# A change to a kernel

A Trainium2 kernel in raw Bass. Each change is traced through the code before it is run; then its result is given, and at the end why.

## The inputs

From the reference program:

~~~python
kernel_name = 'mk_flamingo_gated_d1_seqx_r2_9a6f6f'
~~~

The reference program's inputs, by name, type and shape:

~~~text
x: float32 [4, 1024, 1024]
ctx_1024: float32 [4, 1024, 512]
g_xattn: float32 [1]
g_ffn: float32 [1]
L0_xattn_in_proj_w: float32 [1024, 512]
L0_xattn_conv_w: float32 [1024, 1, 4]
L0_xattn_conv_b: float32 [1024]
L0_xattn_x_proj_w: float32 [64, 1024]
L0_xattn_dt_proj_w: float32 [1024, 32]
L0_xattn_dt_proj_b: float32 [1024]
L0_xattn_A_log: float32 [1024, 16]
L0_xattn_D: float32 [1024]
L0_ffn_router_w: float32 [1024, 16]
L0_ffn_router_b: float32 [16]
L0_ffn_expert_w: float32 [1024, 1024]
L0_ffn_expert_b: float32 [1024]
~~~

## The kernel

This version passes the check below. Parts that the changes do not touch are left out, as marked.

~~~python
from contextlib import ExitStack
import numpy as np
import concourse.bass as bass
from concourse import mybir
ALU = mybir.AluOpType
ACT = mybir.ActivationFunctionType
AX = mybir.AxisListType
F32 = mybir.dt.float32
U32 = mybir.dt.uint32
BF16 = mybir.dt.bfloat16
P = 128
B, L, D = 4, 1024, 1024
DM = 512
KC = DM // P
E = D // P
NS = 16
R = 32
TAPS = 4
HB = 2
T = L // HB
TT = T // P
NC = B * HB
NX = 16
TOPK = B * L // NX
EPS = 1e-5
GN = 2
GQ = NS // GN
G = E * GQ
QN = 2
QG = NS // QN
NQ = 4
QW = NS // NQ
NG = E * QG
NU = E * NS
NST = 8
NDB = 3
BITS = 30
HALO = TAPS - 1
# ... lines 39 to 47 left out
POOL_GROUPS = [g for g in range(NG) if g % QG in (1, 4, 7)]
DVE_GROUPS = [g for g in range(NG) if g not in POOL_GROUPS]
# ... lines 50 to 59 left out
LN2_SLOT = [82 + 16 * t for t in range(TT)]
SQ_SLOT = [s + 1 for s in LN2_SLOT]
RS_SLOT = [s + 2 for s in LN2_SLOT]
XF_SLOT = [s + 5 for s in LN2_SLOT]
# ... lines 64 to 66 left out
LGA_SLOT = [s + 2 for s in LG_SLOT]
SMI_SLOT, EXP_SLOT, SMO_SLOT, ST_SLOT = [LG_SLOT[-1] + 4], [LG_SLOT[-1] + 6], [LG_SLOT[-1] + 8], [LG_SLOT[-1] + 10]
# ... lines 69 to 77 stand in the diff
    tasks = [(j, k) for j, k in at([s + late_by for s in IN_SLOT], g, h) if k > 1]
    if h == 0:
        tasks += [(j, 1) for j, s in enumerate(IN_FIRST) if s + late_by == g - G]
    return tasks
def n(h, K, k):
    return min(h * K + k, NC * K)
def wait(eng, sem, value):
    if value > 0:
        eng.wait_ge(sem, value)
def n_made(groups, h, g):
    return n(h, len(groups), sum(k <= g for k in groups))
def bank_of(h, k):
    return (h * NU + k) % NDB
def mamba_moe(nc, x, ctxT, g_xattn, g_ffn, winT, conv_w, conv_b, xpT, dtpT, dt_b, a_log, dvec,
              router_w, router_b, expert_w, expert_b, consts, row_masks, out):
    with ExitStack() as ctx:
        def sb(name, shape, dt=F32):
            return ctx.enter_context(nc.sbuf_tensor(name, shape, dt))
        def bank(name):
            return ctx.enter_context(nc.psum_tensor(name, [P, 512], F32))
        def sem(name):
            return ctx.enter_context(nc.semaphore(name))
# ... lines 100 to 106 stand in the diff
        cb = sb("cb", [P, E])
        dtb = sb("dtb", [P, E])
        an = sb("an", [P, E * NS])
        dv = sb("dv", [P, E])
        rw = sb("rw", [P, E, NX])
        rb = sb("rb", [1, NX])
        one = sb("one", [1, P])
# ... lines 114 to 116 left out
        ident = con[:]
# ... lines 118 to 121 left out
        ctx_sb = sb("ctx_sb", [P, KC, T])
        xt = sb("xt", [P, TT, D // 2])
        sz = sb("sz", [P, E // 2, T])
        halo = sb("halo", [P, E, HALO])
        halw = [sb(f"halw{i}", [P, E, HALO - i]) for i in range(HALO)]
# ... lines 127 to 133 stand in the diff
        carry = sb("carry", [P, E, NS])
        xr = [sb(f"xr{i}", [P, D]) for i in range(2)]
        xfT = sb("xfT", [P, NPIECE, E // 2, P])
        wk = sb("wk", [P, NRING, T])
        stg = sb("stg", [P, T])
# ... lines 139 to 152 left out
        lg = sb("lg", [P, TT, NX])
# ... lines 154 to 157 left out
        small = sb("small", [P, 16])
        bits = sb("bits", [P, 4], U32)
        bbc = sb("bbc", [P, NS, T])
        cbc = sb("cbc", [P, NS, T])
        pairs += [sb(f"states{i}", [P, 2 * QN, T]) for i in range(2, NST // 2)]
        states = [t[:, QN * i:QN * (i + 1), :] for t in pairs for i in range(2)]
        pDec = [bank(f"pDec{i}") for i in range(NDB)]
        pU = bank("pU")
        pY = bank("pY")
        pA = bank("pA")
        pD = bank("pD")
        pM = bank("pM")
# ... lines 170 to 182 left out
        s_x2w = sem("x2_written")
# ... lines 184 to 187 left out
        s_ns = sem("states_summed")
        s_szp = sem("gate_turned")
        s_szs = sem("turned_gate_on_chip")
        s_xfp = sem("xf_transposed")
        s_lgm = sem("logits_done")
        s_lga = sem("logits_on_chip")
        s_xin = sem("xin_ready")
        s_u = sem("u_ready")
        s_low = sem("xproj_on_chip")
        s_sp = sem("step_size_ready")
# ... lines 198 to 203 stand in the diff
        s_hw = sem("halo_products")
        s_hal = sem("halo_added")
        s_bmd = sem("input_ready_dve")
        s_bmp = sem("input_ready_pool")
        s_scan = sem("scan_done")
# ... lines 209 to 211 left out
        s_skip = sem("skip_added")
# ... lines 213 to 219 left out
        s_rs2 = sem("ln2_rstd")
# ... lines 221 to 223 left out
        s_sto = sem("scores_ready")
        s_dt = sem("dt_ready")
        s_dcp = sem("dtu_in_psum")
        s_hc = sem("states_times_c")
# ... lines 228 to 233 stand in the diff
        s_mask = sem("masks_in")
        s_big = sem("expert_bias_in")
        s_wk = [sem(f"expert_ring{i}_in") for i in range(NRING)]
        s_wres = sem("expert_weights_in")
        s_moe = sem("product_steps")
        s_pe = sem("product_on_chip")
        s_pw = sem("product_written")
        s_ld = [sem(f"tile{i}_back") for i in range(NSLOT)]
# ... lines 242 to 247 stand in the diff
        def spread(t2):
            return t2[:].rearrange("p (a t) -> p a t", a=1).broadcast_to([P, QN, T])
        def tiles_of(t):
            return [t[:, 2 * i:2 * i + 2, :].rearrange("p s t -> p (s t)") for i in range(t.shape[1] // 2)]
        stage = [x for t in (bbc, *pairs, cbc, sz) for x in tiles_of(t)]
        stage += tiles_of(xt) + [xr[0][:], xr[1][:]] + tiles_of(wk)
# ... lines 254 to 256 left out
        def eT(e):
            return slice(e * P, (e + 1) * P)
        ebias = steps[:].rearrange("p a t -> p (a t)")
        masks = pairs[1][:, 3, :][:, 0:2 * P + NC]
        same_expert = masks[:, 0:P]
        earlier = masks[:, P:2 * P]
# ... lines 263 to 271 stand in the diff
        def _(sp):
            def w(dst, src):
                sp.dma_start(dst, src).then_inc(s_w, 16)
# ... lines 275 to 277 left out
            def load_win(h, j):
                wait(sp, s_in, n(h, E, j - 1))
                sp.dma_start(win[j % 2][:], winT[j]).then_inc(s_win[j % 2], 16)
            def store_x2(h, part):
                if h < NC - 1:
                    wait(sp, s_x2, n(h, E, (part + 1) * (E // 2)))
                    sp.dma_start(x2_dram[h, :, :, part * 512:(part + 1) * 512], xt[:]).then_inc(s_x2w, 16)
# ... lines 285 to 298 left out
            def load_x(h, part):
# ... lines 300 to 303 left out
                else:
                    wait(sp, s_x2w, n(h, 32, 16 * part))
                sp.dma_start(x_last[part if h == NC - 1 else 0][:], x[h].rearrange("(t p) d -> p t d", p=P)[
                    :, :, part * 512:(part + 1) * 512]).then_inc(s_x, 16)
            def load_xr(h, t):
                if h == NC - 1:
                    return
                if t == 0:
                    wait(sp, s_x2w, n(h, 32, 32))
                else:
# ... lines 314 to 320 stand in the diff
                    wait(sp, s_moe, c - NRING + 1)
                    sp.dma_start(wk[:, c % NRING, :], expert_w[k * P:(k + 1) * P, hh * 512:(hh + 1) * 512]) \
                        .then_inc(s_wk[c % NRING], 16)
            def store_unit(h, i):
                if h < NC - 1:
                    wait(sp, s_pe, n(h, 2 * TT, i + 1))
                    sp.dma_start(prod_dram[h, :, i // 2, i % 2 * 512:(i % 2 + 1) * 512], stg[:]).then_inc(s_pw, 16)
# ... lines 328 to 335 left out
            def load_b(h, q):
                wait(sp, s_scan, n(h - 1, NU, NS * (E - 1) + QW * q + QN + 1))
# ... lines 338 to 354 left out
            def side(h, g):
# ... lines 356 to 376 left out
                for i, k in at(UW_SLOT, g, h):
                    store_unit(k, i)
                for i, k in at(STB_SLOT, g, h):
                    store_bc(k)
                for i, k in at(LB_SLOT, g, h):
# ... lines 382 to 389 stand in the diff
            w(con[:], consts)
            for dst, src in ((cw, conv_w), (cb, conv_b), (dtb, dt_b), (dv, dvec), (xp, xpT), (al, a_log),
                             (rw, router_w)):
                w(dst if dst is al else dst[:], src)
            w(rb[:], router_b.rearrange("(a s) -> a s", a=1))
# ... lines 395 to 414 left out
            for h in range(NC):
                half(h)
            sp.wait_ge(s_bmd, n(NC, len(DVE_GROUPS), 0))
# ... lines 418 to 425 stand in the diff
                sp.dma_start(pr[i], prod_dram[h, :, t, :]).then_inc(s_ld[i], 16)
                sp.dma_start(x2b[i], x2_dram[h, :, t, :]).then_inc(s_ld[i], 16)
            sp.wait_ge(s_hc, n(NC, NP, 0))
            sp.wait_ge(s_ns, n(NC, NG, 0))
            sp.wait_ge(s_szp, n(NC, E, 0))
# ... lines 431 to 449 stand in the diff
                wait(pe, s_szs, gates)
# ... lines 451 to 456 left out
                for part in range(KC):
                    mm = pe.matmul(pA[:], win[j % 2][:, part, :], ctx_sb[:, part, :],
                                   start=(part == 0), stop=(part == KC - 1))
                mm.then_inc(s_in, 1)
            def xproj(h, part, gates):
                wait(pe, s_szs, gates)
                if part % 2 == 0:
                    wait(pe, s_u, n(h - 1, 2, part // 2 + 1))
                for e in range(part * 2, part * 2 + 2):
                    mm = pe.matmul(pA[0:2 * R, :], xp[:, e, :], u[h % 2][:, e, :], start=(e == 0), stop=(e == E - 1))
# ... lines 467 to 473 left out
            def sum_states(h, g):
                e, q = divmod(g, QG)
                wait(pe, s_hc, n(h, NP, g // 2 + 1))
                if q == 0:
                    wait(pe, s_x2, n(h, E, e))
                    wait(pe, s_diag, n(h, E, e + 1))
                    for t in range(TT):
                        mm = pe.matmul(pY[:, eT(t)], u[h % 2][:, e, eT(t)], ddiag[:], start=(t == 0), stop=False)
                    mm.then_inc(s_skip, 1)
                for i in range(QN):
                    for t in range(TT):
                        mm = pe.matmul(pY[:, eT(t)], states[g % NST][:, i, eT(t)], ident, start=False,
                                       stop=(q == QG - 1 and i == QN - 1 and t == TT - 1), is_transpose=True)
                mm.then_inc(s_ns, 1)
            def turn_gate(h, e, taps, lows):
# ... lines 489 to 491 left out
                wait(pe, s_szs, n(h, E, e))
                for t in range(TT):
                    mm = pe.transpose(pA[:, eT(t)], sz[:, e % (E // 2), eT(t)], ident)
# ... lines 495 to 513 stand in the diff
                wait(pe, s_sp, steps_read)
                pe.matmul(pD[:, 0:NX], one[:], rb[:], start=True, stop=False)
                for f in range(2):
                    piece = piece_of(h, 2 * t + f)
                    for k in range(4):
# ... lines 519 to 540 stand in the diff
                return i, k
            def side(h, g):
# ... lines 543 to 548 left out
                for e, k in at(DTP_SLOT, g, h):
                    f, kf = latest(XFP_SLOT, g)
                    wait(pe, s_xfT, n(h - kf, 2 * TT, f + 1))
# ... lines 552 to 558 left out
            def late(h, g):
                for i, k in at(SUM_SLOT, g, h):
                    sum_states(k, i)
                for e, k in at(SZT_SLOT, g, h):
                    turn_gate(k, e, taps_before(h, g), n(k, 1, 2 if SZT_SLOT[e] > XP_SLOT[0] + G else 1))
# ... lines 564 to 567 left out
                for f, k in at(XFP_SLOT, g, h):
# ... lines 569 to 578 stand in the diff
                pe.wait_ge(s_wf[j], 16)
                for part in range(KC):
                    mm = pe.matmul(pIn[j][:], win_first[j][:, part, :], ctx_sb[:, part, :],
                                   start=(part == 0), stop=(part == KC - 1))
                mm.then_inc(s_in, 1)
            pe.wait_ge(s_w, 16 * NW)
            pe.wait_ge(s_c, 6)
            for e in range(E):
                pe.wait_ge(s_uf, e + 1)
                mm = pe.matmul(pIn[0][0:2 * R, :], xp[:, e, :], u[0][:, e, :], start=(e == 0), stop=(e == E - 1))
# ... lines 589 to 610 stand in the diff
            pe.wait_ge(s_sel, 8)
# ... lines 612 to 617 stand in the diff
                wait(act, s_in, n(h, E, j + 1))
                wait(act, s_skip, n(h - 2, E, j + 1))
                if h % HB == 0:
                    nc.scalar.copy(halo[:, j, :], bank[:, T - HALO:T])
                nc.scalar.activation(u[h % 2][:, j, :], bank[:], ACT.Identity, bias=cb[:, j:j + 1],
                                     scale=cw[:, j, HALO:HALO + 1]).then_inc(s_xin, 1)
# ... lines 624 to 629 left out
            def low(h, bank=pA):
# ... lines 631 to 633 left out
                nc.scalar.activation(xpr[:], bank[0:2 * R, :], ACT.Copy, scale=csc[0:2 * R, 2:3]).then_inc(s_low, 1)
# ... lines 635 to 654 left out
            def gate_out(h, e):
# ... lines 656 to 659 left out
                nc.scalar.copy(szT[(e + 1) % 2][:], pA[:]).then_inc(s_szs, 1)
            def row_mean(h, t):
                k = n(h, 3 * TT, 3 * t)
                wait(act, s_xr[t % 2], n(h, 16 * TT // 2, 16 * (t // 2 + 1)))
                nc.scalar.activation(unread[:], xr[t % 2][:], ACT.Copy, accum_out=sums[:, 0, t:t + 1]).then_inc(s_bn, 1)
                act.wait_ge(s_bn, k + 1)
                nc.scalar.activation(nm2[:, t:t + 1], sums[:, 0, t:t + 1], ACT.Copy, scale=-1.0 / D).then_inc(s_bn, 1)
            def row_variance(h, t):
                act.wait_ge(s_bn, n(h, 3 * TT, 3 * t) + 2)
                nc.scalar.activation(unread[:], xr[t % 2][:], ACT.Square, bias=nm2[:, t:t + 1],
                                     accum_out=sums[:, 1, t:t + 1]).then_inc(s_sq, 1)
                act.wait_ge(s_sq, n(h, TT, t + 1))
                nc.scalar.activation(ve2[:, t:t + 1], sums[:, 1, t:t + 1], ACT.Copy, scale=1.0 / D,
                                     bias=EPS).then_inc(s_bn, 1)
# ... lines 674 to 680 stand in the diff
                                                 bias=bias, scale=scale)
                else:
                    z = nc.scalar.activation(xr[t % 2][:], xr[t % 2][:], ACT.Identity, bias=bias, scale=scale)
# ... lines 684 to 711 stand in the diff
                for e in range(2 * part, 2 * part + 2):
                    gate = sz[:, e % (E // 2), :]
                    nc.scalar.activation(gate, gate, ACT.Silu, bias=ln1[:, h // HB, 1, e:e + 1],
                                         scale=ln1[:, h // HB, 0, e:e + 1]).then_inc(s_sz, 1)
            def logits_out(h, t):
                wait(act, s_lgm, n(h, TT, t + 1))
                if t == 0:
                    wait(act, s_sto, n(h, 1, 0))
                nc.scalar.copy(lg[:, t, :], pD[:, 0:NX]).then_inc(s_lga, 1)
            def router_exp(h):
                wait(act, s_sm, n(h, 3, 1))
                for t in range(TT):
                    z = nc.scalar.activation(lg[:, t, :], lg[:, t, :], ACT.Exp, bias=mx[:, t:t + 1])
                z.then_inc(s_ex, 1)
            def scores(h):
                wait(act, s_sm, n(h, 3, 3))
                for t in range(TT):
                    z = nc.scalar.activation(S_tok[:, t, h, :], lg[:, t, :], ACT.Copy, scale=rc[:, t:t + 1])
                z.then_inc(s_sto, 1)
            def late(h, g):
# ... lines 732 to 737 left out
                for t, k in at(XF_SLOT, g, h):
                    norm_x2(k, t)
                for t, k in at(LN2_SLOT, g, h):
# ... lines 741 to 745 left out
                for _, k in at(EXP_SLOT, g, h):
                    router_exp(k)
# ... lines 748 to 757 stand in the diff
                        diagonal(k, e)
                    for j, k in at_in(XIN_AT, h, g):
                        xin_ready(k, j)
                    for _, k in at(LOW_SLOT, g, h):
                        low(k)
                    for e, k in at(DCP_SLOT, g, h):
                        dtu_copy(k, e)
                    late(h, g)
                    steps_due = at(SP_SLOT, g, h)
                    silus = at(SILU_SLOT, g, h)
                    gates = at(SZ_SLOT, g, h)
                    for e, k in steps_due:
                        softplus(k, e)
                    for part, k in silus:
                        silu_u(k, part)
                    for part, k in gates:
                        gate_silu(k, part)
                    if steps_due or silus or gates:
                        nc.scalar.preload_act_table_set(EXP)
# ... lines 777 to 789 left out
            low(0, pIn[0])
# ... lines 791 to 806 stand in the diff
                if i == 0:
# ... lines 808 to 810 left out
                dst = u[h % 2][:, j, HALO - i:T]
                nc.vector.scalar_tensor_tensor(out=dst, in0=bank[:, 0:T - HALO + i], scalar=cw[:, j, i:i + 1], in1=dst,
                                               op0=ALU.mult, op1=ALU.add).then_inc(s_cv, 1)
            def times_b(h, g):
                e, q = divmod(g, QG)
# ... lines 816 to 818 left out
                wait(dve, s_ns, n(h, NG, g - NST + 1))
                nc.vector.tensor_tensor(states[g % NST], spread(pU), bbc[:, QN * q:QN * (q + 1), :], ALU.mult) \
                    .then_inc(s_bmd, 1)
# ... lines 822 to 860 left out
            def ln1_variance(rows, pairs):
                dve.wait_ge(s_ln1, 2 * pairs)
                nc.vector.tensor_scalar(ve1[:, rows, :], mv1[:, rows, :, 1], EPS, None, ALU.add).then_inc(s_ln1v, 1)
            def ln1_bias(rows, k):
                dve.wait_ge(s_rs1, k)
                nc.vector.scalar_tensor_tensor(out=ln1[:, rows, 1, :], in0=mv1[:, rows, :, 0], scalar=-1.0,
                                               in1=ln1[:, rows, 0, :], op0=ALU.mult, op1=ALU.mult).then_inc(s_ln1b, 1)
                dve.wait_ge(s_ln1b, k)
# ... lines 869 to 875 stand in the diff
                dve.wait_ge(s_bn, k + 1)
                nc.vector.memset(small[:, 15:16], 0.0)
                nc.vector.bn_aggr(mv2[:, t, :], stats[0][:, t, :, :].rearrange("p a s -> p (a s)")).then_inc(s_bn, 1)
                dve.wait_ge(s_bn, k + 2)
                nc.vector.tensor_scalar(nm2[:, t:t + 1], mv2[:, t, 0:1], -1.0, None, ALU.mult)
                nc.vector.tensor_scalar(ve2[:, t:t + 1], mv2[:, t, 1:2], EPS, None, ALU.add).then_inc(s_bn, 1)
            def softmax_in(h):
                dve.wait_ge(s_lga, n(h, TT, TT))
                nc.vector.tensor_reduce(mx[:], lg[:], AX.X, ALU.max, negate=True).then_inc(s_sm, 1)
            def softmax_out(h):
                wait(dve, s_ex, n(h, 1, 1))
                nc.vector.tensor_reduce(sm[:], lg[:], AX.X, ALU.add).then_inc(s_sm, 1)
                dve.wait_ge(s_sm, n(h, 3, 2))
                wait(dve, s_sto, n(h, 1, 0))
                nc.vector.reciprocal(rc[:], sm[:]).then_inc(s_sm, 1)
# ... lines 891 to 899 stand in the diff
                    softmax_out(k)
# ... lines 901 to 908 stand in the diff
                    for i in range(GN):
                        if h < NC:
                            scan_of(h, GN * g + i)
                        if i == 0:
                            add_xs(h, g)
                    for i in range(HALO):
                        for j, k in at_in(CONV_AT + min(i, 1), h, g):
                            conv(k, j, i)
                    late(h, g)
                    if h == 0 and g in LATE_STATS:
                        ln1_stats(LATE_STATS[g])
                    if h == 0 and g == 8:
                        ln1_variance(slice(1, B), 2 * E)
                    if h == 0 and g == 10:
                        ln1_bias(slice(1, B), 2)
# ... lines 924 to 933 left out
            nc.vector.scalar_tensor_tensor(out=csc[:, 2:3], in0=csc[:, 0:1], scalar=tg[:, 0:1], in1=csc[:, 1:2],
                                           op0=ALU.mult, op1=ALU.add).then_inc(s_c, 1)
# ... lines 936 to 944 left out
                    ln1_bias(slice(0, 1), 1)
# ... lines 946 to 975 stand in the diff
            dve.wait_ge(s_sel, 1)
            nc.vector.tensor_tensor_scan(cum, ones, eqm, 0.0, ALU.mult, ALU.add).then_inc(s_sel, 2)
            dve.wait_ge(s_sp2, 1)
            nc.vector.tensor_scalar(small[:, 3:4], pD[:, 2:3], -1.0, float(TOPK), ALU.mult, ALU.add).then_inc(s_sel, 1)
            dve.wait_ge(s_sel, 4)
            nc.vector.tensor_tensor(small[:, 4:5], small[:, 3:4], pD[:, 4:5], ALU.subtract).then_inc(s_sel, 1)
            dve.wait_ge(s_sel, 5)
            nc.vector.scalar_tensor_tensor(out=sele, in0=cum, scalar=small[:, 4:5], in1=eqm,
                                           op0=ALU.is_le, op1=ALU.mult).then_inc(s_sel, 1)
# ... lines 985 to 987 left out
            nc.vector.tensor_tensor(sele, sele, srt, ALU.mult).then_inc(s_sel, 1)
            dve.wait_ge(s_sp2, 2)
            nc.vector.tensor_scalar(coef, pY[:, 0:TT * NC].rearrange("p (t c) -> p t c", t=TT), tg[:, 1:2], None,
# ... lines 991 to 1018 stand in the diff
            for i in range(NC * TT):
# ... lines 1020 to 1023 left out
        def _(pool):
            def step_times_u(h, e):
                wait(pool, s_sp, n(h, E, e + 1))
                wait(pool, s_dcp, n(h, E, e - 1))
                nc.gpsimd.tensor_tensor(dtu[e % 2][:], dt[e % 2], u[h % 2][:, e, :], ALU.mult).then_inc(s_dt, 1)
            def times_b(h, g):
# ... lines 1030 to 1033 left out
                wait(pool, s_ns, n(h, NG, g - NST + 1))
# ... lines 1035 to 1046 left out
            def add_halo(h, part):
                blocks = slice(part * (E // 2), (part + 1) * (E // 2))
                done = (h // HB * 2 + part) * HALO
                wait(pool, s_cv, n(h, HALO * E, HALO * E // 2 * (part + 1)))
                for i in range(HALO):
                    tap = cw[:, blocks, i:i + 1].broadcast_to([P, E // 2, HALO - i])
                    nc.gpsimd.tensor_tensor(halw[i][:, blocks, :], halo[:, blocks, i:HALO], tap, ALU.mult).then_inc(s_hw, 1)
                for i in range(HALO):
                    pool.wait_ge(s_hw, done + i + 1)
                    if i:
                        pool.wait_ge(s_hal, done + i)
                    dst = u[h % 2][:, blocks, 0:HALO - i]
                    nc.gpsimd.tensor_tensor(dst, dst, halw[i][:, blocks, :], ALU.add).then_inc(s_hal, 1)
            def rstd2(h, t):
                wait(pool, s_bn, n(h, 3 * TT, 3 * t + 3))
                nc.gpsimd.tensor_tensor(rs2[:, t:t + 1], ve2[:, t:t + 1], mhalf[:], ALU.pow).then_inc(s_pr, 1)
                pool.wait_ge(s_pr, n(h, TT, t + 1))
                nc.gpsimd.tensor_tensor(nb2[:, t:t + 1], nm2[:, t:t + 1], rs2[:, t:t + 1], ALU.mult).then_inc(s_rs2, 1)
            def late(h, g):
                for i, k in at(CM_SLOT, g, h):
# ... lines 1067 to 1074 stand in the diff
                    late(h, g)
                    for e, k in at(DTU_SLOT, g, h):
                        step_times_u(k, e)
                    if h == 0 and g == 8:
                        ln1_rstd(slice(1, B), 2)
                    for part, k in at(HALO_SLOT, g, h):
                        if k % HB:
                            add_halo(k, part)
# ... lines 1083 to 1087 left out
            step_times_u(0, 0)
            pool.wait_ge(s_ln1, 2 * (STAGED_C - NS // 4))
# ... lines 1090 to 1097 stand in the diff
    early = same & (seg[:, None] < seg[None, :])
    of = seg[:, None] == np.arange(NC)[None, :]
# ... lines 1100 to 1135 left out
~~~

## The check

Each version is built for the chip and then run in the instruction-level simulator with its race detector on. The run must end, and the outputs must be finite and agree with the reference within bounds. A version can fail by a data race, a semaphore race, a deadlock, NaN or inf, wrong values, a read of memory that it has not written, or a refusal by the build. The simulator fills memory that was never written with NaN and refuses most reads of bytes that still belong to an earlier tile.

## Change 1, to the kernel above

~~~diff
--- before.py
+++ after.py
@@ -69,9 +69,11 @@
 UNIT_SLOT = [104 + 8 * i for i in range(2 * TT)]
 STEP_SLOT = [s + k for s in UNIT_SLOT for k in (0, 1, 1, 2, 3, 3, 4, 5)]
 UO_SLOT = [s + 7 for s in UNIT_SLOT]
-SLOTTED = 2
+REST = 8
+SLOTTED = 4
 NRING, NPIECE = 5, 3
-NSLOT, NEARLY = 15, 9
+NSLOT = 9
+NBACK = (NC - 1) * TT - 2
 def at(slots, g, h):
     return [(i, h - s // G) for i, s in enumerate(slots) if s % G == g and 0 <= h - s // G < NC]
 def at_in(late_by, h, g):
@@ -100,7 +102,8 @@
         bc_dram = nc.dram_tensor("bc_scratch", [NC + 1, 2 * NS, T], F32, kind="Internal").ap()
         x2_dram = nc.dram_tensor("x2_scratch", [NC, P, TT, D], F32, kind="Internal").ap()
         prod_dram = nc.dram_tensor("product_scratch", [NC, P, TT, D], F32, kind="Internal").ap()
-        win = [sb(f"win{i}", [P, KC, P]) for i in range(2)]
+        winb = sb("winb", [P, 2, KC, P])
+        win = [winb[:, i] for i in range(2)]
         xp = sb("xp", [P, E, 2 * R])
         dtp = [sb(f"dtp{i}", [R, P]) for i in range(2)]
         cw = sb("cw", [P, E, TAPS])
@@ -127,7 +130,8 @@
         u = [sb(f"u{i}", [P, E, T]) for i in range(2)]
         steps = sb("steps", [P, 2, T])
         dt = [steps[:, i, :] for i in range(2)]
-        dtu = [sb(f"dtu{i}", [P, T]) for i in range(2)]
+        dtub = sb("dtub", [P, 2, T])
+        dtu = [dtub[:, i] for i in range(2)]
         szT = [sb(f"szT{i}", [P, T]) for i in range(2)]
         xpr = sb("xpr", [2 * R, T])
         pairs = [sb(f"states{i}", [P, 2 * QN, T]) for i in range(2)]
@@ -198,6 +202,7 @@
         s_dec = sem("decay_ready")
         s_xf = sem("xf_ready")
         s_xfT = sem("xfT_ready")
+        s_xfTv = sem("xfT_ready_dve")
         s_sz = sem("gate_ready")
         s_ex = sem("router_exp")
         s_cv = sem("conv_taps")
@@ -228,6 +233,7 @@
         s_x2 = sem("x2_ready")
         s_srt = sem("scores_turned")
         s_b = sem("search_step")
+        s_off = sem("count_compared")
         s_cnt = sem("counts_summed")
         s_sel = sem("selection_step")
         s_sp2 = sem("selection_sums")
@@ -242,6 +248,7 @@
         s_o1 = sem("product_biased")
         s_o = sem("tile_done")
         s_st = [sem(f"out{i}_written") for i in range(NSLOT + 1)]
+        LAST, LATE = NC - 1, NC - 2
         block = ctx.enter_context(nc.Block())
         NW = 11
         EXP = "exp_and_others"
@@ -263,9 +270,12 @@
         seg_of = masks[:, 2 * P:2 * P + NC]
         x_last = [xt, ctx_sb]
         wres = bbc[:].rearrange("p s t -> p (s t)").rearrange("p (k d) -> p k d", k=E)
-        product_last = tiles_of(wk) + [xr[0][:], xr[1][:]]
-        p_last = [*pDec, pM]
-        back = [x for t in (cbc, pairs[2], pairs[3], u[0], sz, bbc, u[1]) for x in tiles_of(t)]
+        product_end = {LATE: [None, None, xr[0][:], xr[1][:]],
+                       LAST: tiles_of(wk)[:2] + [winb[:].rearrange("p i k t -> p (i k t)"), dtub[:].rearrange("p i t -> p (i t)")]}
+        p_turn = [pD, pA, pDec[0], pDec[1]]
+        p_end = [pM, pDec[2], pDec[0], pDec[1]]
+        units_end = [(LATE, i) for i in range(SLOTTED, 2 * TT)] + [(LAST, i) for i in range(2 * TT)]
+        back = [x for t in (cbc, pairs[2], pairs[3], u[0], sz) for x in tiles_of(t)]
         pr, x2b = back[0::2], back[1::2]
         srt, junk, gtm, eqm, cum, sele, ones = (pairs[i // 4][:, i % 4, :] for i in range(7))
         @block.sync
@@ -314,7 +324,7 @@
                     wait(sp, s_xfp, n(h, 2 * TT, 2 * (t - 1)))
                 sp.dma_start(xr[t % 2][:], x2_dram[h, :, t, :]).then_inc(s_xr[t % 2], 16)
             def load_step(h, i):
-                if h < NC - 1:
+                if h < LATE or (h == LATE and i < SLOTTED * E):
                     c = n(h, 2 * TT * E, i)
                     k = i % E
                     hh = i // E % 2
@@ -382,8 +392,8 @@
                     load_b(k, i)
                 for i, k in at(LC_SLOT, g, h):
                     load_c(k, i)
-            def half(h):
-                for g in range(G):
+            def half(h, slots=G):
+                for g in range(slots):
                     side(h, g)
             load_ctx(0)
             sp.dma_start(win_first[0], winT[0]).then_inc(s_wf[0], 16)
@@ -418,8 +428,8 @@
             sp.wait_ge(s_bmp, n(NC, len(POOL_GROUPS), 0))
             for k in range(E):
                 sp.dma_start(wres[:, k, :], expert_w[k * P:(k + 1) * P, :]).then_inc(s_wres, 16)
-            for h in range(NC, NC + 2):
-                half(h)
+            half(NC, REST)
+            store_unit(LATE, SLOTTED - 1)
             def load_back(i):
                 h, t = divmod(i, TT)
                 sp.wait_ge(s_pw, 16 * 2 * (i + 1))
@@ -431,19 +441,16 @@
             sp.wait_ge(s_x2w, n(NC - 1, 32, 0))
             sp.dma_start(masks, row_masks).then_inc(s_mask, 16)
             sp.dma_start(ebias, expert_b.rearrange("(a f) -> a f", a=1).broadcast_to([P, D])).then_inc(s_big, 16)
-            for i in range(NEARLY):
-                load_back(i)
-            sp.wait_ge(s_moe, n(NC, 2 * TT * E, 0))
-            for i in range(NEARLY, NSLOT):
+            for i in range(NSLOT):
                 load_back(i)
             for i in range(NC * TT):
                 h, t = divmod(i, TT)
                 sp.wait_ge(s_o, i + 1)
-                slot = i % NSLOT if h < NC - 1 else NSLOT
-                sp.dma_start(out[h, t * P:(t + 1) * P, :], product_last[t] if h == NC - 1 else pr[slot]).then_inc(s_st[slot], 16)
+                slot = i % NSLOT if i < NBACK else NSLOT
+                sp.dma_start(out[h, t * P:(t + 1) * P, :], pr[slot] if i < NBACK else product_end[h][t]).then_inc(s_st[slot], 16)
             for i in range(NSLOT):
-                sp.wait_ge(s_st[i], 16 * len(range(i, NC * TT - TT, NSLOT)))
-            sp.wait_ge(s_st[NSLOT], 16 * TT)
+                sp.wait_ge(s_st[i], 16 * len(range(i, NBACK, NSLOT)))
+            sp.wait_ge(s_st[NSLOT], 16 * (NC * TT - NBACK))
         @block.tensor
         def _(pe):
             def inproj(h, j, gates):
@@ -495,19 +502,52 @@
                 mm.then_inc(s_szp, 1)
             def turn_xf(h, f, steps_read, logits_before):
                 t = f // 2
-                last = h == NC - 1
                 wait(pe, s_xf, n(h, TT, t + 1))
                 wait(pe, s_sp, steps_read)
                 wait(pe, s_lga, logits_before)
-                wait(pe, s_xfT, n(h, 2 * TT, max(f - 1, 0) if last else f))
-                if last and f == 1:
-                    wait(pe, s_szs, n(NC, E, 0))
+                wait(pe, s_xfT, n(h, 2 * TT, f))
                 for k in range(4):
-                    mm = pe.transpose((pA if last and f % 2 else pD)[:, eT(k)], xr[t % 2][:, eT(4 * (f % 2) + k)], ident)
+                    mm = pe.transpose(pD[:, eT(k)], xr[t % 2][:, eT(4 * (f % 2) + k)], ident)
                 mm.then_inc(s_xfp, 1)
+            def turn_end(h, f):
+                t = f // 2
+                pe.wait_ge(s_xf, n(h, TT, t + 1))
+                if h == LATE:
+                    pe.wait_ge(s_sp, n(NC, E, 0))
+                    pe.wait_ge(s_szs, n(NC, E, 0))
+                    pe.wait_ge(s_xfT, n(h, 2 * TT, 6))
+                    pe.wait_ge(s_lga, n(h, TT, 2))
+                elif f < 2:
+                    pe.wait_ge(s_scan, n(NC, NU, 0))
+                elif f < 4:
+                    pe.wait_ge(s_xfT, n(LAST, 2 * TT, 0))
+                elif f % 2:
+                    pe.wait_ge(s_xfTv, f // 2 - 1)
+                else:
+                    pe.wait_ge(s_xfT, n(LAST, 2 * TT, f // 2 - 1))
+                bank = p_turn[(f - 6 if h == LATE else f + 2) % 4]
+                for k in range(4):
+                    mm = pe.transpose(bank[:, eT(k)], xr[t % 2][:, eT(4 * (f % 2) + k)], ident)
+                mm.then_inc(s_xfp, 1)
+            def logits_end(h, t):
+                if h == LATE:
+                    pe.wait_ge(s_bmd, n(NC, len(DVE_GROUPS), 0))
+                    pe.wait_ge(s_xfT, n(h, 2 * TT, 2 * t + 2))
+                else:
+                    pe.wait_ge(s_xfT, n(LAST, 2 * TT, t + 1))
+                    pe.wait_ge(s_xfTv, t + 1)
+                at_end = t - 2 if h == LATE else t + 2
+                dst = pU[:, at_end * NX:(at_end + 1) * NX]
+                pe.matmul(dst, one[:], rb[:], start=True, stop=False)
+                for f in range(2):
+                    piece = piece_of(h, 2 * t + f)
+                    for k in range(4):
+                        mm = pe.matmul(dst, piece[:, k, :], rw[:, 4 * f + k, :], start=False, stop=(f == 1 and k == 3))
+                mm.then_inc(s_lgm, 1)
             def piece_of(h, f):
-                if h == NC - 1:
-                    return u[1][:, f, :].rearrange("p (k t) -> p k t", k=4)
+                if h == LAST or (h == LATE and f >= 6):
+                    piece = u[1][:, f, :] if h == LAST else dtub[:, f - 6]
+                    return piece.rearrange("p (k t) -> p k t", k=4)
                 return xfT[:, (h * 2 * TT + f) % NPIECE]
             def logits(h, t, steps_read):
                 wait(pe, s_xfT, n(h, 2 * TT, 2 * t + 2))
@@ -519,22 +559,27 @@
                         mm = pe.matmul(pD[:, 0:NX], piece[:, k, :], rw[:, 4 * f + k, :],
                                        start=False, stop=(f == 1 and k == 3))
                 mm.then_inc(s_lgm, 1)
-            def product_step(h, i, bank=pM):
+            def product_step(h, i):
                 unit, k = divmod(i, E)
                 t, hh = divmod(unit, 2)
                 c = n(h, 2 * TT * E, i)
                 if k == 0:
-                    wait(pe, s_pe, n(h, 2 * TT, unit) if bank is pM else 0)
+                    wait(pe, s_pe, n(h, 2 * TT, unit))
                 if k % 4 == 0:
                     wait(pe, s_xfT, n(h, 2 * TT, 2 * t + k // 4 + 1))
-                if h == NC - 1:
+                wait(pe, s_wk[c % NRING], 16 * (c // NRING + 1))
+                pe.matmul(pM[:], piece_of(h, 2 * t + k // 4)[:, k % 4, :], wk[:, c % NRING, :],
+                          start=(k == 0), stop=(k == E - 1)).then_inc(s_moe, 1)
+            def product_end_step(j):
+                unit, k = divmod(j, E)
+                h, i = units_end[unit]
+                t, hh = divmod(i, 2)
+                if j == 0:
                     pe.wait_ge(s_wres, 16 * E)
-                    weights = wres[:, k, hh * 512:(hh + 1) * 512]
-                else:
-                    wait(pe, s_wk[c % NRING], 16 * (c // NRING + 1))
-                    weights = wk[:, c % NRING, :]
-                pe.matmul(bank[:], piece_of(h, 2 * t + k // 4)[:, k % 4, :], weights, start=(k == 0), stop=(k == E - 1)) \
-                    .then_inc(s_moe, 1)
+                if k == 0:
+                    pe.wait_ge(s_pe, n(LATE, 2 * TT, SLOTTED + max(unit - len(p_end) + 1, 0)))
+                pe.matmul(p_end[unit % len(p_end)][:], piece_of(h, 2 * t + k // 4)[:, k % 4, :],
+                          wres[:, k, hh * 512:(hh + 1) * 512], start=(k == 0), stop=(k == E - 1)).then_inc(s_moe, 1)
             def latest(slots, g):
                 when, i, k = max(((s % G) if (s % G) <= g else (s % G) - G, i, s // G + (0 if (s % G) <= g else 1))
                                  for i, s in enumerate(slots))
@@ -569,10 +614,10 @@
                     t, kt = latest(LG_SLOT, g)
                     turn_xf(k, f, steps_read, n(h - kt, TT, t + 1))
                 for i, k in at(STEP_SLOT, g, h):
-                    if k < NC - 1 or i < SLOTTED * 2 * E:
+                    if k < LATE or (k == LATE and i < SLOTTED * E):
                         product_step(k, i)
-            def half(h):
-                for g in range(G):
+            def half(h, slots=G):
+                for g in range(slots):
                     side(h, g)
             pe.wait_ge(s_ctx, 16)
             for j in range(E):
@@ -589,22 +634,30 @@
             mm.then_inc(s_xp, 1)
             dtproj(0, 0)
             dtproj(0, 1)
-            for h in range(NC + 2):
+            for h in range(NC):
                 half(h)
+            half(NC, REST)
+            logits_end(LATE, 2)
+            turn_end(LATE, 6)
+            turn_end(LATE, 7)
+            turn_end(LAST, 0)
+            turn_end(LAST, 1)
+            logits_end(LATE, 3)
+            for t in range(1, TT):
+                turn_end(LAST, 2 * t)
+                turn_end(LAST, 2 * t + 1)
+                logits_end(LAST, t - 1)
+            logits_end(LAST, TT - 1)
             pe.wait_ge(s_sto, n(NC, 1, 0))
             pe.wait_ge(s_mask, 16)
             pe.wait_ge(s_x2, n(NC, E, 0))
             for j in range(TT):
                 mm = pe.transpose(pY[:, eT(j)], S_tok[:, j, :, :].rearrange("p c s -> p (c s)"), ident)
             mm.then_inc(s_srt, 1)
-            pe.wait_ge(s_scan, n(NC, NU, 0))
-            pe.wait_ge(s_pe, n(NC - 1, 2 * TT, 2 * SLOTTED))
-            rest = range(SLOTTED * 2 * E, 2 * TT * E)
             for i in range(BITS):
-                pe.wait_ge(s_b, i * 4 + (2 + 2))
+                pe.wait_ge(s_b, 2 + 3 * i + 2)
                 pe.matmul(pD[:, 0:1], same_expert, small[:, 0:1], start=True, stop=True).then_inc(s_cnt, 1)
-                for k in rest[i * len(rest) // BITS:(i + 1) * len(rest) // BITS]:
-                    product_step(NC - 1, k, p_last[k // E % len(p_last)])
+                product_end_step(i)
             pe.wait_ge(s_sel, 3)
             pe.matmul(pD[:, 2:3], same_expert, small[:, 1:2], start=True, stop=True)
             pe.matmul(pD[:, 4:5], earlier, cum[:, T - 1:T], start=True, stop=True).then_inc(s_sp2, 1)
@@ -612,6 +665,8 @@
             for j in range(TT):
                 mm = pe.matmul(pY[:, j * NC:(j + 1) * NC], sele[:, eT(j)], seg_of, start=True, stop=True)
             mm.then_inc(s_sp2, 1)
+            for j in range(BITS, len(units_end) * E):
+                product_end_step(j)
         @block.scalar
         def _(act):
             def xin_ready(h, j, bank=pA):
@@ -674,7 +729,7 @@
             def norm_x2(h, t):
                 wait(act, s_rs2, n(h, TT, t + 1))
                 bias, scale = nb2[:, t:t + 1], rs2[:, t:t + 1]
-                if h == NC - 1:
+                if h == LAST:
                     act.wait_ge(s_xfp, n(h, 2 * TT, 2 * (t - 1)))
                     for part in range(2):
                         z = nc.scalar.activation(xr[t % 2][:, part * 512:(part + 1) * 512], x_last[part][:, t, :], ACT.Identity,
@@ -684,28 +739,39 @@
                 z.then_inc(s_xf, 1)
             def xfT_out(h, f):
                 wait(act, s_xfp, n(h, 2 * TT, f + 1))
-                if h == NC - 1:
-                    if f == 0:
-                        act.wait_ge(s_skip, n(h, E, E))
-                    nc.scalar.copy(u[1][:, f, :], (pA if f % 2 else pD)[:]).then_inc(s_xfT, 1)
-                else:
-                    p = n(h, 2 * TT, f)
-                    t0, f0 = divmod(p - NPIECE, 2)
-                    wait(act, s_lgm, t0 + 1)
-                    wait(act, s_moe, (2 * t0 + 1) * E + 4 * (f0 + 1))
-                    nc.scalar.copy(xfT[:, p % NPIECE].rearrange("p k t -> p (k t)"), pD[:]).then_inc(s_xfT, 1)
-            def unit_out(h, i, bank=pM):
+                p = n(h, 2 * TT, f)
+                t0, f0 = divmod(p - NPIECE, 2)
+                wait(act, s_lgm, t0 + 1)
+                wait(act, s_moe, (2 * t0 + 1) * E + 4 * (f0 + 1))
+                nc.scalar.copy(xfT[:, p % NPIECE].rearrange("p k t -> p (k t)"), pD[:]).then_inc(s_xfT, 1)
+            def xfT_late(f):
+                act.wait_ge(s_xfp, n(LATE, 2 * TT, f + 1))
+                act.wait_ge(s_bmp, n(NC, len(POOL_GROUPS), 0))
+                nc.scalar.copy(dtub[:, f - 6], p_turn[f - 6][:]).then_inc(s_xfT, 1)
+            def xfT_last(f):
+                act.wait_ge(s_xfp, n(LAST, 2 * TT, f + 1))
+                if f == 0:
+                    act.wait_ge(s_skip, n(NC, E, 0))
+                nc.scalar.copy(u[1][:, f, :], p_turn[(f + 2) % 4][:]).then_inc(s_xfT, 1)
+            def unit_out(h, i):
                 done = n(h, 2 * TT, i)
                 wait(act, s_moe, E * (done + 1))
-                if h == NC - 1:
-                    t = i // 2
-                    if t >= 2:
-                        act.wait_ge(s_xfp, n(NC, 2 * TT, 0))
-                    dst = product_last[t][:, i % 2 * 512:(i % 2 + 1) * 512]
+                wait(act, s_pw, 16 * done)
+                nc.scalar.copy(stg[:], pM[:]).then_inc(s_pe, 1)
+            def unit_end(j):
+                h, i = units_end[j]
+                act.wait_ge(s_moe, E * (n(h, 2 * TT, i) + 1))
+                if j == 0:
+                    act.wait_ge(s_xfp, n(NC, 2 * TT, 0))
+                nc.scalar.copy(product_end[h][i // 2][:, i % 2 * 512:(i % 2 + 1) * 512], p_end[j % len(p_end)][:]) \
+                    .then_inc(s_pe, 1)
+            def logits_end(h):
+                act.wait_ge(s_lgm, n(h, TT, TT))
+                if h == LAST:
+                    act.wait_ge(s_sto, n(h, 1, 0))
+                    nc.scalar.copy(lg[:].rearrange("p t s -> p (t s)"), pU[:, 2 * NX:6 * NX]).then_inc(s_lga, TT)
                 else:
-                    wait(act, s_pw, 16 * done)
-                    dst = stg[:]
-                nc.scalar.copy(dst, bank[:]).then_inc(s_pe, 1)
+                    nc.scalar.copy(lg[:, 2:4, :].rearrange("p t s -> p (t s)"), pU[:, 0:2 * NX]).then_inc(s_lga, 2)
             def gate_silu(h, part):
                 wait(act, s_zx[part % 2], n(h, 32, 16 * (part // 2 + 1)))
                 act.wait_ge(s_ln1b, 2 if h >= HB else 1)
@@ -748,10 +814,9 @@
                 for _, k in at(ST_SLOT, g, h):
                     scores(k)
                 for i, k in at(UO_SLOT, g, h):
-                    if k < NC - 1 or i < 2 * SLOTTED:
-                        unit_out(k, i)
-            def half(h):
-                for g in range(G):
+                    unit_out(k, i)
+            def half(h, slots=G):
+                for g in range(slots):
                     if h < NC:
                         decays(h, g)
                     for e, k in at(DIAG_SLOT, g, h):
@@ -791,16 +856,41 @@
             softplus(0, 0)
             nc.scalar.preload_act_table_set(EXP)
             dtu_copy(0, 0)
-            for h in range(NC + 2):
+            for h in range(NC):
                 half(h)
-            for i in range(2 * SLOTTED, 2 * TT):
-                unit_out(NC - 1, i, p_last[i % len(p_last)])
-            for i in range(NSLOT, (NC - 1) * TT):
+            half(NC, REST)
+            xfT_late(6)
+            xfT_late(7)
+            norm_x2(LAST, 0)
+            norm_x2(LAST, 1)
+            xfT_last(0)
+            logits_end(LATE)
+            norm_x2(LAST, 2)
+            router_exp(LATE)
+            xfT_last(2)
+            scores(LATE)
+            norm_x2(LAST, 3)
+            xfT_last(4)
+            xfT_last(6)
+            logits_end(LAST)
+            router_exp(LAST)
+            scores(LAST)
+            def load_again(i):
                 h, t = divmod(i, TT)
                 slot = i % NSLOT
                 act.wait_ge(s_st[slot], 16 * (i // NSLOT))
-                nc.scalar.dma_start(pr[slot], prod_dram[h, :, t, :]).then_inc(s_ld[slot], 16)
+                if i < NBACK:
+                    nc.scalar.dma_start(pr[slot], prod_dram[h, :, t, :]).then_inc(s_ld[slot], 16)
                 nc.scalar.dma_start(x2b[slot], x2_dram[h, :, t, :]).then_inc(s_ld[slot], 16)
+            act.wait_ge(s_pw, 16 * n(LATE, 2 * TT, SLOTTED))
+            act.wait_ge(s_x2w, n(LAST, 32, 0))
+            again = iter(range(NSLOT, (NC - 1) * TT))
+            for j in range(len(units_end)):
+                unit_end(j)
+                for _ in range(2 if j > 5 else 0):
+                    load_again(next(again))
+            for i in again:
+                load_again(i)
         @block.vector
         def _(dve):
             def conv(h, j, i, bank=pA):
@@ -869,7 +959,8 @@
             def ln2_stats(h, t):
                 k = n(h, 3 * TT, 3 * t)
                 dve.wait_ge(s_x2, n(h, E, E))
-                dve.wait_ge(s_rs2, n(h, TT, t))
+                if t == 0:
+                    dve.wait_ge(s_rs2, n(h, TT, 0))
                 for i in range(2):
                     z = nc.vector.bn_stats(stats[0][:, t, i, :], x_last[i][:, t, :])
                 z.then_inc(s_bn, 1)
@@ -891,9 +982,6 @@
             def late(h, g):
                 for e, k in at(Y_SLOT, g, h):
                     y_out(k, e)
-                for t, k in at(LN2_SLOT, g, h):
-                    if k == NC - 1:
-                        ln2_stats(k, t)
                 for _, k in at(SMI_SLOT, g, h):
                     softmax_in(k)
                 for _, k in at(SMO_SLOT, g, h):
@@ -901,8 +989,8 @@
             def add_xs(h, g):
                 for e, k in at(X2_SLOT, g, h):
                     add_x(k, e)
-            def half(h):
-                for g in range(G):
+            def half(h, slots=G):
+                for g in range(slots):
                     for i, k in at(BM_SLOT, g, h):
                         if i in DVE_GROUPS:
                             times_b(k, i)
@@ -946,30 +1034,42 @@
             for i in range(E - 1, 10):
                 ln1_stats(i)
             ln1_stats(10)
-            for h in range(NC + 2):
+            for h in range(NC):
                 half(h)
-            thr, bit, cand, step = (bits[:, i:i + 1] for i in range(4))
+            half(NC, REST)
+            def xfT_last(f):
+                dve.wait_ge(s_xfp, n(LAST, 2 * TT, f + 1))
+                nc.vector.tensor_copy(u[1][:, f, :], p_turn[(f + 2) % 4][:]).then_inc(s_xfTv, 1)
+            for t in range(TT):
+                ln2_stats(LAST, t)
+            xfT_last(1)
+            softmax_in(LATE)
+            xfT_last(3)
+            softmax_out(LATE)
+            xfT_last(5)
+            xfT_last(7)
+            softmax_in(LAST)
+            softmax_out(LAST)
+            thr, cand, other, off = (bits[:, i:i + 1] for i in range(4))
+            dve.wait_ge(s_ns, n(NC, NG, 0))
+            nc.vector.memset(ones, 1.0)
+            nc.vector.memset(cand, 1 << (BITS - 1))
+            nc.vector.memset(other, 3 << (BITS - 2)).then_inc(s_b, 1)
             dve.wait_ge(s_srt, 1)
-            dve.wait_ge(s_ns, n(NC, NG, 0))
             nc.vector.tensor_copy(srt, pY[:]).then_inc(s_b, 1)
-            nc.vector.memset(thr, 0)
-            nc.vector.memset(ones, 1.0)
-            nc.vector.memset(bit, 1 << (BITS - 1)).then_inc(s_b, 1)
-            def search(i):
-                dve.wait_ge(s_b, i * 4 + 2)
-                nc.vector.tensor_tensor(cand, thr, bit, ALU.bitwise_or).then_inc(s_b, 1)
-                dve.wait_ge(s_b, i * 4 + 3)
+            for i in range(BITS):
+                bit = 1 << (BITS - 1 - i)
+                dve.wait_ge(s_b, 2 + 3 * i)
+                if i:
+                    nc.vector.tensor_scalar(other, cand, bit >> 1, None, ALU.bitwise_xor)
                 nc.vector.tensor_scalar(junk, srt, cand.bitcast(F32), 0.0, ALU.is_ge, ALU.add,
-                                        accum_out=small[:, 0:1]).then_inc(s_b, 1)
+                                        accum_out=small[:, 0:1]).then_inc(s_b, 2)
                 dve.wait_ge(s_cnt, i + 1)
-                nc.vector.scalar_tensor_tensor(out=step, in0=pD[:, 0:1], scalar=float(TOPK), in1=bit,
-                                               op0=ALU.is_ge, op1=ALU.mult).then_inc(s_b, 1)
-                dve.wait_ge(s_b, i * 4 + 5)
-                nc.vector.tensor_scalar(bit, bit, 1, None, ALU.logical_shift_right)
-                nc.vector.tensor_tensor(thr, thr, step, ALU.bitwise_or).then_inc(s_b, 1)
-            for i in range(BITS):
-                search(i)
-            dve.wait_ge(s_b, BITS * 4 + 2)
+                nc.vector.tensor_scalar(off, pD[:, 0:1], float(TOPK), float(bit), ALU.is_lt, ALU.mult).then_inc(s_off, 1)
+                dve.wait_ge(s_off, i + 1)
+                nc.vector.tensor_tensor(thr if i == BITS - 1 else cand, cand if i == BITS - 1 else other, off,
+                                        ALU.bitwise_xor).then_inc(s_b, 1)
+            dve.wait_ge(s_b, 2 + 3 * BITS)
             thf = thr.bitcast(F32)
             nc.vector.tensor_scalar(gtm, srt, thf, 0.0, ALU.is_gt, ALU.add, accum_out=small[:, 1:2])
             nc.vector.tensor_scalar(eqm, srt, thf, None, ALU.is_equal).then_inc(s_sel, 1)
@@ -991,28 +1091,32 @@
                                     ALU.mult).then_inc(s_sel, 1)
             dve.wait_ge(s_sel, 9)
             dve.wait_ge(s_big, 16)
+            def product_at(i):
+                h, t = divmod(i, TT)
+                return pr[i % NSLOT] if i < NBACK else product_end[h][t]
             def biased(i):
                 h, t = divmod(i, TT)
-                slot = i % NSLOT
-                if h == NC - 1:
-                    dve.wait_ge(s_pe, n(NC, 2 * TT, 0))
-                    product = product_last[t]
+                if i < NBACK:
+                    dve.wait_ge(s_ld[i % NSLOT], 32 * (i // NSLOT + 1))
                 else:
-                    dve.wait_ge(s_ld[slot], 32 * (i // NSLOT + 1))
-                    product = pr[slot]
+                    dve.wait_ge(s_pe, n(h, 2 * TT, 2 * t + 2))
+                product = product_at(i)
                 nc.vector.tensor_tensor(product, product, ebias, ALU.add).then_inc(s_o1, 1)
             def finish(i):
                 h, t = divmod(i, TT)
                 slot = i % NSLOT
                 dve.wait_ge(s_o1, i + 1)
                 scale = coef[:, t, h:h + 1]
-                if h == NC - 1:
+                product = product_at(i)
+                if h == LAST:
                     for part in range(2):
-                        product = product_last[t][:, part * 512:(part + 1) * 512]
-                        z = nc.vector.scalar_tensor_tensor(out=product, in0=product, scalar=scale, in1=x_last[part][:, t, :],
+                        half_of = product[:, part * 512:(part + 1) * 512]
+                        z = nc.vector.scalar_tensor_tensor(out=half_of, in0=half_of, scalar=scale, in1=x_last[part][:, t, :],
                                                            op0=ALU.mult, op1=ALU.add)
                 else:
-                    z = nc.vector.scalar_tensor_tensor(out=pr[slot], in0=pr[slot], scalar=scale, in1=x2b[slot],
+                    if i >= NBACK:
+                        dve.wait_ge(s_ld[slot], 32 * (i // NSLOT) + 16)
+                    z = nc.vector.scalar_tensor_tensor(out=product, in0=product, scalar=scale, in1=x2b[slot],
                                                        op0=ALU.mult, op1=ALU.add)
                 z.then_inc(s_o, 1)
             biased(0)
@@ -1067,8 +1171,8 @@
                     times_c(k, i)
                 for t, k in at(RS_SLOT, g, h):
                     rstd2(k, t)
-            def half(h):
-                for g in range(G):
+            def half(h, slots=G):
+                for g in range(slots):
                     for i, k in at(BM_SLOT, g, h):
                         if i in POOL_GROUPS:
                             times_b(k, i)
@@ -1090,8 +1194,12 @@
             for i in POOL_GROUPS:
                 if BM_SLOT[i] < 0:
                     times_b(0, i)
-            for h in range(NC + 2):
+            for h in range(NC):
                 half(h)
+            half(NC, REST)
+            for t in range(TT):
+                pool.wait_ge(s_xf, n(LATE, TT, t + 1))
+                rstd2(LAST, t)
 def _row_masks():
     seg, ex = np.arange(P) // NX, np.arange(P) % NX
     same = ex[:, None] == ex[None, :]
~~~

### Trace

1. Hunks in order. Constants: T=512, TT=4, NC=8, E=8, G=64, LATE=6, LAST=7, NBACK=26.
- Constants: `REST=8`, `SLOTTED=4`, `NSLOT=9`, `NBACK`.
- `winb`, `dtub`: the pairs become single tensors of the same size.
- New semaphores `s_xfTv`, `s_off`.
- `product_end`, `p_turn`, `p_end`, `units_end`; `back` loses `bbc` and `u[1]`.
- SP: `load_step` gate, `half(NC, REST)`, an extra `store_unit`, new output slots.
- PE: `turn_end`, `logits_end` (pU), `product_end_step`, a new tail.
- ACT: `xfT_late`, `xfT_last`, `unit_end`, `logits_end`, `load_again`.
- DVE: `ln2_stats` moved, `xfT_last`, new search, `product_at`.
- Pool: a `rstd2` tail.

2. What the shortened loop reaches. Slot s of half k runs at h=k+s//64, g=s%64. The loop now ends at (8,7). LAST gets s≤71 and LATE gets s≤135.
- LN2_SLOT = 82, 98, 114, 130; SQ +1; RS +2 (132 at most); XF +5 = 87, 103, 119, 135. All of LATE's fit, and none of LAST's run in the loop.
- UNIT_SLOT = 104, 112, 120, 128, 136, ... up to 160. Units 0..3 have steps up to 133 and UO slots 111, 119, 127, 135. LATE's units 0..3 fit, matching `SLOTTED=4`. The ungated `unit_out` never reaches LAST (111>71).
- UW_SLOT, XFP_SLOT, LG_SLOT, SUM, Y and X2 slots are left out. The tail code presumes 6 turns, 2 logits tiles and 3 stores for LATE, and complete scan work for LAST.

3. `xfT` ring. LATE pieces 0..5 take slots (48+f)%3 = 0,1,2,0,1,2. Units 4,5 (t=2) read pieces 4,5 from slots 1,2, and nothing later writes the ring. Piece 5 waits `s_moe` ≥ (2·25+1)·8+4 = 412, which is step 27 of LATE (base 384), inside unit 3 and in the loop. Units 6,7 read `dtub`.

4. PE and ACT tail, deadlock test.
- `logits_end(LATE,2)` waits `s_xfT`≥54 (piece 5) and for all DVE `times_b`, the readers of pU.
- `turn_end(LATE,6/7)` writes pD and pA. It waits `s_xf`≥28 (slot 135), `s_lga`≥26, `s_sp` and `s_szs`.
- `xfT_late` raises `s_xfT` to 55, 56. The LAST even pieces give 57..60, and `s_xfTv` gives 1..4.
- Banks for LAST, (f+2)%4: f0 pDec0, f1 pDec1, f2 pD, f3 pA, f4 pDec0, f5 pDec1, f6 pD, f7 pA.
- f2, f3 wait 56, both late copies. f4 waits 57 (f0 copied). f5 waits `s_xfTv` 1 (f1). f6 waits 58 (f2). f7 waits `s_xfTv` 2 (f3). Each wait names the last reader of that bank.
- `norm_x2(LAST,0)` waits `s_xfp`≥54, but overwrites xr[0], last read by LATE t=2 turns (counts 53, 54). `norm_x2(LAST,1)` waits 56. t=2 waits 58, t=3 waits 60. PE reaches 60 after `logits_end(LATE,3)` and `s_xf`≥30, both available earlier.
- DVE `xfT_last(3)` follows `softmax_in(LATE)` (`s_lga`≥28), which ACT gives after `s_lgm`≥28. No cycle appears.

5. pU logits. Columns: LATE 0:16, 16:32; LAST 32:96. Each group opens with `start=True` and finishes before the next opens. The Trainium skill, "PSUM — Partial Sum Buffer", states that this clears bits and not data, so earlier groups survive.
Bank conflict? ACT `logits_end(LATE)` reads `pU[:, 0:2*NX]` after `s_lgm`≥28. PE `logits_end(LAST,0)` writes `pU[:, 32:48]`, in the same bank. The same page warns that disjoint columns still collide. PE waits `s_xfT`≥57 and `s_xfTv`≥1. Count 57 comes from `xfT_last(0)`, which stands before `logits_end(LATE)` on ACT, so it does not cover the read. PE first runs `turn_end(LAST,2)` and `(LAST,3)`, which wait `s_xf`≥30 from `norm_x2(LAST,1)`, also before that read. `norm_x2(LAST,2)` (`s_xf` 31) follows the read, but it is first awaited by `turn_end(LAST,4)`, after `logits_end(LAST,0)`. No printed wait orders this write against the ACT read. The bytes are disjoint, the bank is shared.

6. `u[1]` overwrite. ACT f=0 waits `s_skip`≥64. DVE `xfT_last(1)` has no such wait, but `ln2_stats` before it waits `s_x2`≥64, downstream of all LAST sums. Closed through that chain. Pool's `step_times_u` reads are upstream of the scans, hence of `s_x2`.

7. `dtub`. `xfT_late` waits `s_bmp` complete, not `s_dcp`. `dtu_copy` presumably runs on ACT earlier, but its lines are left out. Later `unit_end` writes `product_end[LAST][3]`=`dtub` at j=10, 11, after `s_moe` shows units 2,3 (its last PE readers) done.

8. LAST norm stats. `s_bn` base 84: t gives 3t+1..3t+3, all from DVE after `s_x2` and `s_rs2`≥28. Pool `rstd2(LAST,t)` overwrites rs2[t] and nb2[t] after `s_xf`≥24+t+1, LATE's reader. DVE writes nm2[t] after `s_rs2`≥28, and Pool's LATE reads are done. `mv2` and `stats` slices are per t. The `bn_aggr` waits k+1 and k+2 are met by DVE's own counts.

9. Softmax sharing. ACT `logits_end(LAST)` waits `s_sto`≥7, and `scores(LATE)` waited `s_sm`≥21, so DVE reads of `lg` are over. `softmax_in(LAST)` overwrites `mx` after `s_lga`≥32. Ordered.

10. End products. `s_moe` runs 416 onward in order, and n(h,8,i)+1 is continuous: 53..64. Unit u waits `s_pe`≥52+max(u−3,0): unit 0 waits for LATE's unit 3 out of pM, and unit 4 waits for unit 0's copy. pDec0 and pDec1 were last read by f4 and f5, covered by `s_sto`≥8. xr writes wait `s_xfp`≥64. wk tiles are free once `s_moe` passes 416. Steps 0..29 need only `s_pe` 52.

11. Search. `s_b` = 2 after setup; each trip adds 2+1. PE waits 3i+4. The `other` xor has no increment of its own; the following `junk` instruction adds 2. `off` waits `s_cnt`, which follows that. The DVE wait for 2+3i is met exactly. Arithmetic: at trip i, cand holds the tested bit, other = cand^(bit>>1), and off = bit if count<TOPK. The next cand = other^off, which is correct. Trip 0 has other = 3<<28 = cand^(1<<28). `float(bit)` is a power of two, exact into U32. `bit>>1`=0 at the last trip is unused. The xor immediate is an integer on U32, like the removed shift. Each pD count read precedes the next matmul through `s_b`.

12. Back loads. `back` has 8+2+2+4+2 = 18 tiles, 9 slots. `s_pw` total is 52·16, and i=25 needs 16·52. `load_again` covers i=9..27: 12 loads in the unit loop and 7 after. For i=26 (slot 8): `s_st`≥32 from i=8, 17; `s_ld` 64+16 = 80. For i=27 (slot 0): `s_st`≥48 from i=0, 9, 18; `s_ld` 96+16 = 112. The counts agree. ACT blocks at j=6 on store 0, which needs `s_sp2` 2; PE issues that before the remaining steps. At j=11, loads up to i=20 need only earlier stores. No cycle. `s_st[9]` totals 6·16.

13. Weighing. The counts, bank rotation and search arithmetic close. One access stays open: the ACT copy from `pU[:, 0:2*NX]` against the PE matmul into `pU[:, 32:48]`, including the bank-wide bit clear of its `start=True`. No semaphore orders them on any schedule. A detector that tracks PSUM by bank should report it as a race. If it tracks bytes only, the version would likely pass. The forecast is a PSUM bank conflict on pU.

Verdict before the run: it fails with a data race (chance of passing: 30 in 100).

### Result

The version failed with a data race.

~~~text
PsumBankConflict: PSUM bank conflict (core 0): Activation READ(pU) and the earlier PE WRITE(pU) both use PSUM bank 3, partitions 0-31, and nothing orders them: the earlier instruction is PE instruction #5906 and engine Activation is only synchronized with PE instructions through #5892.
Prior Instruction I-9865 :  PE Matmult out=[dt.float32@pU_set+32:[[512, 128], [1, 16]]] in=[dt.float32@rw_set+64:[[128, 128], [1, 16]], dt.float32@u1_set+512:[[4096, 128], [1, 128]]] start_tensor_calc=False stop_tensor_calc=False tile_size=(128, 128) tile_position=(0, 0) 
Current Instruction I-14296 : ACT TensorCopy out=[dt.float32@lg_set+32:[[64, 128], [1, 32]]] in=[dt.float32@pU_set:[[512, 128], [1, 32]]]  update:S[logits_on_chip]+=2
~~~

## Trying a fix

Step 5, weighed again in step 13, found it: `pU_set+32` is `logits_end(LAST, 0)`, `lg_set+32` the ACT copy in `logits_end(LATE)`. #5906 comes 14 instructions after #5892: eight transposes, the bias matmul, five products. PE must wait for that copy, `s_lga` at 28.

~~~diff
--- before.py
+++ after.py
@@ -537,4 +537,5 @@
                     pe.wait_ge(s_xfT, n(LAST, 2 * TT, t + 1))
                     pe.wait_ge(s_xfTv, t + 1)
+                    pe.wait_ge(s_lga, n(LAST, TT, 0))
                 at_end = t - 2 if h == LATE else t + 2
                 dst = pU[:, at_end * NX:(at_end + 1) * NX]
~~~

`s_lga` reaches 28 only when ACT has read `pU[:, 0:2 * NX]`, so every LAST write to that bank follows it. That copy needs `s_lgm` at 28, from `logits_end(LATE, 3)`, and earlier ACT work that needs PE only up to `turn_end(LAST, 0)`; no cycle forms. The later increment of `TT` follows this wait. What remains is a second fault, perhaps in left-out slots or the new search and output counts, which recount cleanly. Chance of passing: 80 in 100.

The patched version passed the check.

The pass confirms that the pair on pU was the only fault this check reports; the patched version was not run on a chip. The patch cures it: LAST's logits start after the ACT copy. For tiles 1 to 3 the wait is already met. PE's turns from `turn_end(LAST, 4)` on already stood behind that copy, through `s_xf` at 31, so what the wait newly puts behind it is `logits_end(LAST, 0)`. Putting ACT's `logits_end(LATE)` before `xfT_last(0)` would also order the pair. The forecast's "every LAST write to that bank" should name the logits only: in-loop `times_b` work reads pU, filled earlier.

## Why change 1 failed

The deciding rule, in the Trainium skill, "PSUM — Partial Sum Buffer": two engines on one bank and quadrant at once collide even on disjoint columns. That page reports status 1004 and wrong reads on a chip when the accesses overlap (not run). Before the change, `logits` used pD, and `turn_xf` waited on `s_lga` before rewriting it.

The trace in hindsight. Step 5 decided it, by treating the two column ranges as one bank and placing the counts that PE waits for from ACT, `s_xfT` at 57 and `s_xf` at 30, before the ACT read. It named `s_xfTv` at 1 without placing it: DVE raises it before `softmax_in(LATE)`, with no wait on that read, so it gives no cover either. The message settles step 13's doubt: between two engines the detector judges PSUM by bank and quadrant, not by bytes. Step 2 presumed LATE's turn, logits and store counts from left-out slot lists; step 6 took `s_x2` as downstream of the sums without the lines; step 7 presumed that `dtu_copy` runs earlier on ACT: its call in ACT's `half` is printed, but its body and `DCP_SLOT` are left out. The patched version keeps those lines unchanged, which clears them in the simulator only. No second fault was named.

To carry over. When a change packs the matmul outputs of two stages into different columns of one PSUM bank, check for each ScalarE or VectorE read that it waits for the last PE write before it in the same bank and 32-partition quadrant, and that the next PE write there waits, directly or through other engines' waits, on a count raised by the read itself, by a later compute instruction of the reading engine or by its drain; disjoint columns give no protection.
